# A change to a kernel

A Trainium2 kernel in Tile. Each change is traced through the code before it is run; then its result is given, and at the end why.

## The kernel

This version passes the check below. Parts that the changes do not touch are left out, as marked.

~~~python
from contextlib import ExitStack, contextmanager
from functools import partial
import numpy as np
import concourse.bass as bass
import concourse.tile as tile
from concourse import mybir
from concourse._compat import with_exitstack
from concourse.masks import make_identity
F32 = mybir.dt.float32
I32 = mybir.dt.int32
AF = mybir.ActivationFunctionType
ALU = mybir.AluOpType
AX = mybir.AxisListType
PSUM = bass.MemoryType.PSUM
P = 128
S = 512
D = 256
S2 = 64
NT = S // P
KC = D // P
# ... lines 21 to 26 left out
def _pipeline(units, stages, later=None, pieces=1):
    units = list(units)
# ... lines 29 to 33 left out
        for _ in range(pieces):
# ... lines 35 to 39 left out
def decoder_kernel(ctx: ExitStack, tc: tile.TileContext, a: dict, out: bass.AP):
    nc = tc.nc
    NB = a["x"].shape[0]
    NE = a["mo_w1"].shape[0]
# ... lines 44 to 48 left out
    pe, act, dve, pool, sp = nc.tensor, nc.scalar, nc.vector, nc.gpsimd, nc.sync
    const = ctx.enter_context(tc.tile_pool(name="const", bufs=1))
    ring = ctx.enter_context(tc.tile_pool(name="ring", bufs=8))
    work = ctx.enter_context(tc.tile_pool(name="work", bufs=2))
    pp = {}
    @contextmanager
    def psum(name, s, t, o):
        pool_of = partial(tc.tile_pool, space=PSUM, reuse_waits="tile")
# ... lines 57 to 63 left out
    def phase(name):
        return tc.tile_pool(name=name, bufs=2, side="right", reuse_waits="tile")
    def slot(name):
        return ring.tile([P, SLOT], F32, tag="slot", name=name)
    def s_tile(name):
        return pp["s"].tile([P, 2, 512], F32, tag="s", name=name)
    def t_tile(name):
        return pp["t"].tile([P, 4, P], F32, tag="t", name=name)
    def o_tile(name):
        return pp["o"].tile([P, 512], F32, tag="o", name=name)
    def u_tile(name):
        return t_tile(name).rearrange("p i n -> p (i n)") if pp["one"] else o_tile(name)
# ... lines 76 to 82 left out
    ident = const.tile([P, P], F32, name="ident")
# ... lines 84 to 86 left out
    one = const.tile([1, 1], F32, name="one")
# ... lines 88 to 97 left out
    xs = [const.tile([P, NT, D], F32, name=f"x{b}") for b in range(NB)]
    def load_x(b):
        sp.dma_start(out=xs[b], in_=a["x"][b].rearrange("(i p) d -> p i d", p=P))
    load_x(0)
    def rows(w):
        return w.rearrange("(c p) n -> p c n", p=P)
# ... lines 104 to 115 left out
    sp.dma_start(out=wkT, in_=rows(a["l0_wkT"]))
    sp.dma_start(out=wvT, in_=rows(a["l0_wvT"]))
    sp.dma_start(out=wdown, in_=rows(a["l0_wdown"]))
    sp.dma_start(out=wq0, in_=rows(a["l0_wq"]))
    sp.dma_start(out=wupk[0:64], in_=a["l0_wupk"])
    sp.dma_start(out=wupv[0:64], in_=a["l0_wupv"])
    sp.dma_start(out=fall, in_=a["decay"][0].partition_broadcast(P))
    sp.dma_start(out=rise, in_=a["decay"][S - 1].partition_broadcast(P))
# ... lines 124 to 126 left out
    sp.dma_start(out=decay, in_=a["decay"].rearrange("(i p) n -> p i n", p=P))
    sp.dma_start(out=wo0, in_=rows(a["l0_wo"]))
# ... lines 129 to 132 left out
    sp.dma_start(out=wup, in_=rows(a["ff_wexp"]))
    sp.dma_start(out=wdnT, in_=rows(a["ff_wconT"]))
    upb = const.tile([P, 8], F32, name="upb")
    sp.dma_start(out=upb, in_=a["ff_upb"].rearrange("(c p) -> p c", p=P))
    dnb = const.tile([P, D], F32, name="dnb")
    dnb2 = work.tile([P, D], F32, tag="r", name="dnb2", bufs=1)
    sp.dma_start(out=dnb, in_=a["ff_bcon"].partition_broadcast(P))
    sp.dma_start(out=dnb2, in_=a["ff_dbias"].partition_broadcast(P))
    bo1 = const.tile([P, D], F32, name="bo1")
    sp.dma_start(out=bo1, in_=a["xa_bo"].partition_broadcast(P))
    ctxT = const.tile([P, KC, NB * S2], F32, name="ctxT")
    sp.dma_start(out=ctxT, in_=rows(a["ctxT"]))
    small = const.tile([P, 16], F32, name="small")
    sp.dma_start(out=small, in_=a["small"])
    hmask, rev = small[:, 0:8], small[:, 8:16]
    def transposed(dst, src, width=D):
        for c in range(width // P):
            t = t_tile("tT")
# ... lines 151 to 153 left out
    def x_transposed(b):
        xT = work.tile([P, KC, S], F32, tag="xT", name="xT")
        transposed(xT, xs[b])
        return xT
    def norm_tiles():
        return [work.tile([P, NT, n], F32, tag=tag, name=tag) for tag, n in (("st", 6), ("mv", 2))]
# ... lines 160 to 173 left out
        def scaling(held=lambda instruction: instruction):
# ... lines 175 to 189 left out
    def r_tile():
        return work.tile([P, NT, D], F32, tag="r", name="r", bufs=1)
# ... lines 192 to 214 left out
        return ph.tile([P, 2, n], F32, tag="p", name="p", bufs=bufs)
    def pt_tile(bufs=2):
        return ph.tile([P, 2, NT, P], F32, tag="pt", name="pt", bufs=bufs)
    def col(name, n):
        return work.tile([P, n], F32, tag=name, name=name, bufs=4)
    def masked_softmax(s, p, m, n, scale, sums, at):
        nm = col("nm", 2)
        for j in range(2):
            dve.tensor_tensor_reduce(
# ... lines 224 to 226 left out
                scale=-scale,
# ... lines 228 to 232 left out
        for j in range(2):
            act.activation(
                p[:, j, 0:n], p[:, j, 0:n], AF.Exp,
                bias=nm[:, j : j + 1], scale=-1.0, accum_out=sums[:, at + j : at + j + 1],
# ... lines 237 to 243 left out
    def butterfly_ops(bfly, bias_row, ahead=4):
# ... lines 245 to 275 left out
        waiting, coefs, last = [], 0, None
        for fetch, run, mult in stages():
            waiting.append((fetch and fetch(), run, mult))
            coefs += fetch is not None
            while coefs == ahead:
                w, run, mult = waiting.pop(0)
                if w is not None:
                    last, coefs = w, coefs - 1
                run(*([last] if mult else []))
                yield
        for w, run, mult in waiting:
            last = w if w is not None else last
            run(*([last] if mult else []))
            yield
    live = {}
    def nothing(*_):
        pass
    def l0_prepare(b):
        def turn(c):
            if c == 0:
                live["xT", b] = work.tile([P, KC, S], F32, tag="xT", name="xT")
            t = t_tile("tT")
# ... lines 298 to 300 left out
        def latent():
            xT = live["xT", b]
            latT = work.tile([P, S], F32, tag="lat", name="lat")
# ... lines 304 to 321 left out
    def l0_bank(name):
        return t_tile(name).rearrange("p i n -> p (i n)")
# ... lines 324 to 327 left out
        act.activation(k, s, AF.Identity, bias=aug)
# ... lines 329 to 344 left out
    def l0_maxima(b, g, i):
        q, k = live["q", b, g], live["k", b, g]
        mx = live["mx", b, g]
# ... lines 348 to 352 left out
        def most(heads):
            for h in heads:
                dve.tensor_tensor_reduce(
# ... lines 356 to 358 left out
                    scale=1.0,
# ... lines 360 to 395 left out
        live[name, b, g] = t
    def l0_probs(b, g, kt):
        kr, kf, qf, qr = [live[name, b, g] for name in ("kr", "kf", "qf", "qr")]
        diag = live["diag", b, g]
        keys = slice(kt * P, (kt + 1) * P)
        s2 = [s_tile("s_st") for _ in range(2)]
        heads = [(s2[h // 2][:, h % 2, :], h, slice(32 * h, 32 * h + 32)) for h in range(4)]
        if kt > 0:
            for s, h, r in heads:
                pe.matmul(s[:, 0 : kt * P], lhsT=kf[r, keys], rhs=qr[r, 0 : kt * P], start=True, stop=True)
        if kt < NT - 1:
            for s, h, r in heads:
                pe.matmul(s[:, (kt + 1) * P : S], lhsT=kr[r, keys], rhs=qf[r, (kt + 1) * P : S], start=True, stop=True)
        for s, h, r in heads:
            pe.transpose(s[:, keys], diag[:, kt, h, :], ident)
        pts = []
        for s in s2:
            pt = ph.tile([P, 2, S], F32, tag="pt", name="pt", bufs=2)
            act.activation(pt, s, AF.Exp, scale=1.0 / 16.0)
            pts.append(pt)
        live["pt", b, g, kt] = pts
    def l0_values(b, g, kt):
        pts = live.pop(("pt", b, g, kt))
        if kt == 0:
            live["o", b, g] = o_tile("o_pv")
        v, o = vaug[b % 2], live["o", b, g]
        for h in range(4):
            n = (4 * g + h) * 17
            pe.matmul(
                o[32 * h : 32 * h + 32, :],
                lhsT=v[:, kt, n : n + 32],
                rhs=pts[h // 2][:, h % 2, :],
                start=(kt == 0),
                stop=(kt == NT - 1),
            )
        if kt == NT - 1:
            oT = ph.tile([P, S], F32, tag="oT", name="oT", bufs=1)
            act.copy(oT, live.pop(("o", b, g)))
# ... lines 434 to 436 left out
    def l0_finish(b, g):
        if g == 0:
            live["att", b] = work.tile([P, NT, D], F32, tag="att", name="att")
        oT, att = live.pop(("oT", b, g)), live["att", b]
        t = t_tile("tO")
        for i in range(NT):
            pe.transpose(t[:, i, :], oT[:, i * P : (i + 1) * P], ident)
        t = t.rearrange("p i (h n) -> p i h n", n=32)
        rsum = col("rsum", 16).rearrange("p (i h) -> p i h", i=NT)
        dve.reciprocal(rsum, t[:, :, :, 16])
        dve.tensor_tensor(
            att[:, :, g * 64 : (g + 1) * 64].rearrange("p i (h n) -> p i h n", h=4),
            t[:, :, :, 0:16],
            rsum.unsqueeze(3).to_broadcast([P, NT, 4, 16]),
            ALU.mult,
        )
    def l0_output(b):
        made = {}
        def turn(c):
            if c == 0:
                if b == NB - 1:
                    made["aT"] = work.tile([P, KC, S], F32, tag="xT", name="aT")
# ... lines 459 to 461 left out
            t = t_tile("tT")
            for i in range(NT):
                pe.transpose(t[:, i, :], live["att", b][:, i, c * P : (c + 1) * P], ident)
            act.copy(aT[:, c, :], t.rearrange("p i n -> p (i n)"))
        def product(i2):
# ... lines 467 to 469 left out
            o = t_tile("o_out").rearrange("p (j i) n -> p j (i n)", j=2)
# ... lines 471 to 476 left out
            dve.tensor_tensor(r[:, 2 * i2 : 2 * i2 + 2, :], o, xs[b][:, 2 * i2 : 2 * i2 + 2, :], ALU.add)
            if b == NB - 1:
                statistics(made["norm"], r, (2 * i2, 2 * i2 + 1))
                if i2 == 1:
                    normed(xs[b], r, on_act=True, then=ends, norm=made["norm"])
        def scaled_parts():
# ... lines 483 to 488 left out
            yield
            yield
            statistics(made["norm"], r, (2, 3))
            yield
            ve = work.tile([P, NT], F32, tag="ve", name="ve")
            rs = work.tile([P, NT], F32, tag="rs", name="rs")
            dve.tensor_scalar(ve, mv[:, :, 1], LN_EPS, None, ALU.add)
            pool.tensor_tensor(rs, ve, mhalf, ALU.pow)
            yield
            dve.scalar_tensor_tensor(ve, mv[:, :, 0], -1.0, rs, ALU.mult, ALU.mult)
            yield
            for i in range(NT):
# ... lines 501 to 506 stand in the diff
        pool.memset(mneg, 0.0)
        for n in range(2):
            pool.memset(vaug[n], 1.0)
        scored = slot("scored").rearrange("p (h n) -> p h n", h=4)
        diags = [slot(f"diag{i}").rearrange("p (i h n) -> p i h n", i=NT, h=4) for i in range(2)]
        bias_row = bfly.tile([1, 1024], F32, name="bias_row")
# ... lines 513 to 518 stand in the diff
        with tc.manual_schedule(engines=ALL):
            turn0, turn1, latent, values0, values1 = l0_prepare(0)
            turn0()
            turn1()
            dve.tensor_tensor(wkT, wkT, wvT, ALU.add)
            pool.memset(wlat[:, :, 64:P], 0.0)
            o = o_tile("o_wlat")
            for c in range(KC):
                for k in range(KC):
                    pe.matmul(
                        o[:, c * 64 : (c + 1) * 64],
                        lhsT=wkT[:, k, c * P : (c + 1) * P],
                        rhs=wdown[:, k, :],
                        start=(k == 0),
                        stop=(k == KC - 1),
                    )
            act.copy(wlat[:, :, 0:64], o[:, 0 : KC * 64].rearrange("p (c n) -> p c n", c=KC))
            latent()
            l0_project(*units[0])
            for name in ("kr", "kf"):
                l0_scaled(*units[0], name)
            for i, piece in enumerate((values0, partial(l0_project, *units[1]), values1, nothing)):
                whole(*units[0], i)
                piece()
            l0_query(*units[2])
            l0_most(*units[0])
# ... lines 545 to 551 stand in the diff
                    maxima = [(*units[1], i) for i in range(NT)] + maxima
                ahead = units[n + 3] if n + 3 < len(units) else None
                after = units[n + 1] if n + 1 < len(units) else None
                if g == 0:
                    before = l0_prepare(b + 1) if b + 1 < NB else [nothing] * 5
                turn0, turn1, latent, values0, values1 = before
                turned0, turned1, product0, product1, scaled_parts = output or [nothing] * 4 + [None]
                close = {kt: [] for kt in range(NT)}
                wide = {kt: [] for kt in range(NT)}
                shift_at = 1 if n else 2
                if after:
                    close[shift_at].append(partial(l0_shift, *after))
                if n:
                    close[2].append(partial(l0_finish, *units[n - 1]))
                if ahead:
                    wide[1].append(partial(l0_query, *ahead))
                    wide[2].append(partial(l0_key, *ahead))
                if n == 0:
                    wide[0].append(partial(l0_key, *units[2]))
                    close[0].append(turn0)
                    close[1].append(turn1)
                elif g == 0:
                    wide[0].append(turn0)
                    wide[3].append(turn1)
                elif g == 1:
                    close[0].append(turned0)
                    wide[0].append(latent)
                    wide[3].append(turned1)
                elif g == 2:
                    wide[0].append(product0)
                    wide[3].append(values0)
# ... lines 583 to 594 stand in the diff
                        l0_values(*units[n - 1], NT - 1)
                    for piece in close[kt]:
                        piece()
                    rest[0]()
                    if after and kt == shift_at - 1 and n:
                        l0_most(*after)
                    next(parts, None)
# ... lines 602 to 612 stand in the diff
                        l0_most(*after)
                    if kt == 2 and n and g == 0:
                        output = l0_output(b - 1)
                    if (g, kt) == (2, 0) and scaled_parts:
# ... lines 617 to 707 stand in the diff
            live["pt", b] = ph.tile([P, 8, S], F32, tag="pt", name="pt", bufs=1)
        pt = live["pt", b]
        for c in range(2):
# ... lines 711 to 717 stand in the diff
        for c in range(KC):
# ... lines 719 to 725 stand in the diff
                )
        oT = ph.tile([P, KC, S], F32, tag="oT", name="oT", bufs=1)
        for c in range(KC):
            act.copy(oT[:, c, :], s[:, c, :])
# ... lines 730 to 741 stand in the diff
        for i in range(NT):
            dve.reciprocal(
                rsum[:, i, :].rearrange("p (c r e) -> p c r e", c=KC, r=4),
                sums[:, i, :].rearrange("p (r c e) -> p c r e", c=KC, r=4),
            )
        rx = ph.tile([P, NT, D], F32, tag="rx", name="rx", bufs=1)
        for i2 in range(2):
            t = t_tile("tO")
            for j in range(2):
                i = 2 * i2 + j
                for c in range(KC):
                    pe.transpose(t[:, 2 * j + c, :], oT[:, c, i * P : (i + 1) * P], ident)
            two = slice(2 * i2, 2 * i2 + 2)
            dve.tensor_tensor(
                rx[:, two, :].rearrange("p i (h n) -> p (i h) n", n=16),
                t.rearrange("p i (h n) -> p (i h) n", n=16),
                rsum[:, two, :].rearrange("p i h -> p (i h)").unsqueeze(2).to_broadcast([P, 32, 16]),
                ALU.mult,
            )
            (pool if b else dve).tensor_tensor(rx[:, two, :], rx[:, two, :], xs[b][:, two, :], ALU.add)
        normed(xs[b], rx, on_act=True, then=backs)
    pieces, backs, ends, pluses = [], [], [], []
    def ffn(b):
        xT = turned_x(b, ph.tile([P, KC, S], F32, tag="xF", name="xF", bufs=1))
        made = {}
        def up(f):
            s = o_tile("s_h") if f % 2 else t_tile("s_h").rearrange("p i n -> p (i n)")
            for c in range(KC):
                pe.matmul(
                    s,
                    lhsT=wup[:, c, f * P : (f + 1) * P],
                    rhs=xT[:, c, :],
                    start=(c == 0),
                    stop=(c == KC - 1),
                )
            act.activation(gates[f], s, AF.Gelu, bias=upb[:, f : f + 1])
        def plus():
            made["xb"] = work.tile([P, NT, D], F32, tag="att", name="xb")
            pool.tensor_tensor(made["xb"], xs[b], dnb.unsqueeze(1).to_broadcast([P, NT, D]), ALU.add)
        def down(n):
            if n == 0:
                made["r"] = r_tile()
            xb, r = made["xb"], made["r"]
            i, half = n // 2, n % 2
            i2, j = i // 2, i % 2
            if j == 0 and half == 0:
                made["o"] = (t_tile("o_out").rearrange("p i n -> p (i n)") if i2 else o_tile("o_out")).rearrange(
                    "p (i n) -> p i n", i=2
                )
            for f in range(4 * half, 4 * half + 4):
                pe.matmul(
                    made["o"][:, j, :],
                    lhsT=gates[f][:, i * P : (i + 1) * P],
                    rhs=wdn[:, f, :],
                    start=(f == 0),
                    stop=(f == 7),
                )
            if j == 0 or half == 0:
                return
            two = slice(2 * i2, 2 * i2 + 2)
            dve.tensor_tensor(r[:, two, :], made["o"], xb[:, two, :], ALU.add)
            if i2 == 1:
                normed(xs[b], r, on_act=True, then=ends)
        pluses.append(plus)
# ... lines 806 to 820 stand in the diff
            for j in range(4):
                pe.transpose(t[:, j, :], wdnT[:, j % 2, (f + j // 2) * P : (f + j // 2 + 1) * P], ident)
            act.copy(wdn[:, f : f + 2, :].rearrange("p f n -> p (f n)"), t.rearrange("p j n -> p (j n)"))
        steps_ = [(b, i) for b in range(NB) for i in range(NT)]
        turn0, turn1, product0, product1, _ = unfinished
        def some(n):
            for _ in range(n):
                if pieces:
                    pieces.pop(0)()
# ... lines 830 to 865 stand in the diff
                l0x_back(b - 1)
            some(2)
            if i == 0:
                l0x_values(b - 1)
            if n < len(steps_):
# ... lines 871 to 890 stand in the diff
    def big_tile(name, bufs=1):
        return ph.tile([P, 8, S], F32, tag="big", name=name, bufs=bufs)
    dram = ctx.enter_context(tc.tile_pool(name="dram", bufs=1, space=bass.MemoryType.DRAM))
    rows_in = dram.tile([NE * REGION, ROW], F32, name="rows_in")
    total = dram.tile([NB * S + P, D], F32, name="total")
    keep = ctx.enter_context(tc.tile_pool(name="routing", bufs=1))
    inumbers = keep.tile([P, NB * NT + NE], I32, name="inumbers")
    numbers = keep.tile([P, NB * NT + NE], F32, name="numbers")
    tokens_at = keep.tile([P, NB * NT + 1], F32, name="tokens_at")
    pool.iota(inumbers[:, 0 : NB * NT + 1], pattern=[[P, NB * NT + 1]], base=0, channel_multiplier=1)
    dve.tensor_copy(tokens_at, inumbers[:, 0 : NB * NT + 1])
    zero = keep.tile([P, ROW], F32, name="zero")
# ... lines 903 to 905 left out
    for n in range(NE * REGION // (NT * P)):
        sp.dma_start(out=fills[n], in_=zero.unsqueeze(1).to_broadcast([P, NT, ROW]))
    def l1_turn(b, c):
        if c == 0:
            live["xT", b] = work.tile([P, KC, S], F32, tag="xT", name="xT")
        t = t_tile("tT")
        for i in range(NT):
            pe.transpose(t[:, i, :], xs[b][:, i, c * P : (c + 1) * P], ident)
        act.copy(live["xT", b][:, c, :], t.rearrange("p i n -> p (i n)"))
    def l1_latent(b):
        xT = live["xT", b]
        latT = work.tile([P, S], F32, tag="lat", name="lat")
        o = t_tile("o_lat").rearrange("p i n -> p (i n)")
        for k in range(KC):
            pe.matmul(o, lhsT=wkdT[:, k, :], rhs=xT[:, k, :], start=(k == 0), stop=(k == KC - 1))
        act.copy(latT, o)
        live["lat", b] = latT
    def l1_query(b, c):
        s = live["qk_of", b, c] = s_tile("s_q")
        for kc in range(KC):
            pe.matmul(
                s[:, 0, :],
                lhsT=wqT[:, kc, c * P : (c + 1) * P],
                rhs=live["xT", b][:, kc, :],
# ... lines 930 to 932 left out
    def l1_key(b, c):
        s = live["qk_of", b, c]
        pe.matmul(s[:, 1, :], lhsT=wkuT[:, c * P : (c + 1) * P], rhs=live["lat", b], start=True, stop=True)
    def l1_rope(b, c):
        s = live.pop(("qk_of", b, c))
        qk = ph.tile([P, 2, S], F32, tag="qk", name="qk")
        other = turned[:, c % 2]
        dve.tensor_tensor(other, s, cs[:, 1, :].unsqueeze(1).to_broadcast([P, 2, S]), ALU.mult)
        dve.tensor_tensor(qk, s, cs[:, 0, :].unsqueeze(1).to_broadcast([P, 2, S]), ALU.mult)
# ... lines 942 to 945 left out
    def l1_v(b, c):
        latT = live["lat", b]
        t = t_tile("t_v")
        for j in range(NT):
            pe.matmul(
                t[:, j, :], lhsT=latT[:, j * P : (j + 1) * P], rhs=wvuT[:, c * P : (c + 1) * P], start=True, stop=True
            )
        v = ph.tile([P, NT, P], F32, tag="vc", name="vc")
        act.copy(v, t)
        live["v", b, c] = v
    units = [(b, c) for b in range(NB) for c in range(8)]
# ... lines 957 to 959 left out
    def scaled(p, sums, n):
        rsum = col("rsum", 4)
        dve.reciprocal(rsum[:, 0:2], sums[:, 0:2])
# ... lines 963 to 966 left out
    def l1_scores(b, c):
        qk = live["qk", b, c]
        for m in range(3):
            if m == 0:
                ss = [t_tile("s_sc").rearrange("p i n -> p (i n)") for _ in range(2)]
            else:
                s = s_tile("s_sc")
                ss = [s[:, j, :] for j in range(2)]
            p = live["p", b, c, m] = ph.tile([P, 2, sum(i + 1 for i in GROUPS[m]) * P], F32, tag=f"p{m}", name="p")
            for i, at in zip(GROUPS[m], starts(m)):
                n = (i + 1) * P
                for j in range(2):
                    h = 64 * j
                    pe.matmul(
                        ss[j][:, at : at + n],
# ... lines 982 to 986 left out
                live["s", b, c, i] = [s[:, at : at + n] for s in ss], p[:, :, at : at + n], col("sums", 2), col("nm", 2)
        del live["qk", b, c]
    def l1_maxima(b, c, i):
        ss, p, _, nm = live["s", b, c, i]
        for j in range(2):
            dve.tensor_tensor_reduce(
# ... lines 993 to 995 left out
                scale=-1.0 / 8.0,
# ... lines 997 to 1001 left out
    def l1_exps(b, c, i, heads=(0, 1)):
        _, p, sums, nm = live["s", b, c, i]
# ... lines 1004 to 1007 left out
    def l1_scaling(b, c, i):
        _, p, sums, _ = live.pop(("s", b, c, i))
# ... lines 1010 to 1015 left out
    def l1_transposes(b, c, m):
        p = live.pop(("p", b, c, m))
        pt = pt_tile(bufs=3)
# ... lines 1019 to 1025 left out
    def l1_values(b, c):
        v = live.pop(("v", b, c))
        o = o_tile("o_pv")
        for m in BEHIND:
            pt = live.pop(("pt", b, c, m))
# ... lines 1031 to 1045 left out
    def l1_out(b):
# ... lines 1047 to 1057 left out
        def added(i2):
            two = slice(2 * i2, 2 * i2 + 2)
# ... lines 1060 to 1066 left out
        def scale(i2):
# ... lines 1068 to 1081 left out
    with phase("l1_self") as ph, tc.manual_schedule(engines=ALL):
# ... lines 1083 to 1089 left out
        output, kept = [], nothing
        for n in range(len(units) + 1):
# ... lines 1092 to 1143 left out
            if behind:
                kept = l1_values(*behind)
                if behind[1] == 7:
                    output = l1_out(behind[0])
# ... lines 1148 to 1163 left out
        sp.dma_start(out=dst, in_=rows(a[name]))
    NC2 = NB * S2
    HALF = (S + S2) // 2
# ... lines 1167 to 1179 left out
    def l1x_context_values(b):
# ... lines 1181 to 1183 left out
        both = work.tile([P, S], F32, tag="lat", name="both")
# ... lines 1185 to 1190 left out
    def l1x_share(b):
        live["xT", b] = work.tile([P, KC, S], F32, tag="xT", name="xT")
        for c in range(KC):
            t = t_tile("tT")
# ... lines 1195 to 1197 left out
    def l1x_project(b, c, what):
        xT = live["xT", b]
# ... lines 1200 to 1227 left out
    def l1x_scores(b, c, i):
        q, k = live["q", b, c], live["k", b, c]
        p = p_tile(S + S2, bufs=4)
        sums = col("sums", 4)
        nm = col("nm", 2)
        ss = [s_tile("s_sc")[:, :, 0:HALF] for _ in range(2)]
# ... lines 1234 to 1243 left out
    def l1x_exps(b, c, i):
        ss, p, sums, nm = live.pop(("s", b, c, i))
# ... lines 1246 to 1250 left out
    def l1x_scaling(b, c, i):
        p, sums = live["p", b, c, i]
        scaled(p, sums, S + S2)
    def l1x_transposes(b, c, i, meanwhile):
        p, _ = live.pop(("p", b, c, i))
        p = p.rearrange("p j n -> p (j n)")
        if i == 0:
            live["pt", b, c] = pts[c % 2], ph.tile([P, S], F32, tag="pt2", name="pt2")
        pt, pt2 = live["pt", b, c]
# ... lines 1260 to 1263 left out
        for j, copy in ((0, dve.tensor_copy), (1, act.copy)):
# ... lines 1265 to 1268 left out
    def l1x_values(b, c):
        o = o_tile("o_pv")
        pt, pt2 = live.pop(("pt", b, c))
# ... lines 1272 to 1283 left out
    def l1x_out(b):
# ... lines 1285 to 1295 left out
        def fresh():
            return work.tile([P, NT, 6], F32, tag="st", name="st"), work.tile([P, NT, 2], F32, tag="mv", name="mv")
        def scale(dst, src, norm, rs, two):
# ... lines 1299 to 1303 left out
        def product(i2):
# ... lines 1305 to 1312 left out
            two = slice(2 * i2, 2 * i2 + 2)
# ... lines 1314 to 1330 left out
    sp.dma_start(out=gb[:, 0, :], in_=a["mo_gamma"].rearrange("(c p) -> p c", p=P))
    sp.dma_start(out=gb[:, 1, :], in_=a["mo_beta"].rearrange("(c p) -> p c", p=P))
    rw = keep.tile([P, KC, NE], F32, name="rw")
    sp.dma_start(out=rw, in_=rows(a["mo_rwT"]))
# ... lines 1335 to 1349 left out
    def e_tile(name):
        return work.tile([P, NT, NE], F32, tag=name, name=name, bufs=1)
    def e_col(name):
        return work.tile([P, NT], F32, tag=name, name=name, bufs=1)
# ... lines 1354 to 1359 left out
        xnT = work.tile([P, KC, S], F32, tag="xT", name="xnT")
# ... lines 1361 to 1387 left out
        act.activation(pr, pr, AF.Exp, scale=1.0 / 1.5)
# ... lines 1389 to 1404 left out
        rest = e_tile("rest")
# ... lines 1406 to 1409 left out
        pr, (picks, rest) = live.pop(("pr", b)), live.pop(("picks", b))
        picks.append(greatest(e_tile("pick1"), rest))
        picked = work.tile([P, NT + 1, NE], F32, tag="both", name="both", bufs=1)
        pool.memset(picked[:, NT, :], 0.0)
        both, z = picked[:, 0:NT, :], live["z", b]
# ... lines 1415 to 1421 left out
        tiles = picked.rearrange("p i e -> p (i e)")
# ... lines 1423 to 1447 left out
        at = steps[:, 0 : ETILES : every]
# ... lines 1449 to 1488 left out
    tables_rows = ctx.enter_context(tc.tile_pool(name="rows", bufs=1))
# ... lines 1490 to 1505 left out
        tiles, pairs, cum, more = e_vec("tiles"), e_vec("pairs"), e_vec("cum2"), e_vec("more")
# ... lines 1507 to 1531 left out
        at, _, size = where[n]
# ... lines 1533 to 1539 left out
        sp.dma_start(out=xr, in_=by_tile[bass.ds(m, size)].rearrange("i p d -> p i d"))
        sp.dma_start(out=w1, in_=a["mo_w1"][bass.ds(e, 1)].rearrange("o (c p) n -> p (o c) n", p=P))
        sp.dma_start(out=w2, in_=a["mo_w2"][bass.ds(e, 1)].rearrange("o (f p) n -> p (o f) n", p=P))
# ... lines 1543 to 1561 left out
        _, w1, _, _ = live["load", n]
# ... lines 1563 to 1581 left out
        _, mine, size = where[n]
        h = live.pop(("h", n))
        xr, _, w2, cells = live.pop(("load", n))
# ... lines 1585 to 1619 left out
        steps_ = [(b, c, i) for b in range(NB) for c in range(4) for i in range(NT)]
        aside = {}
# ... lines 1622 to 1680 left out
    ph = ctx.enter_context(phase("l1_experts"))
# ... lines 1682 to 1690 left out
        sp.dma_start(out=halves[b], in_=total[b * S : (b + 1) * S, :].rearrange("(p i) d -> p i d", p=P))
# ... lines 1692 to 1704 left out
    rope = np.stack([np.tile(cos.T, (2, 1)), np.tile(sin.T, (2, 1))])
    p = np.arange(P)
    causal = np.zeros((P, S), f)
# ... lines 1708 to 1717 left out
    ctx = i["ctx_1024"].reshape(-1, D)
# ... lines 1719 to 1773 left out
~~~

## The check

Each version is built for the chip and then run in the instruction-level simulator with its race detector on. The run must end, and the outputs must be finite and agree with the reference within bounds. A version can fail by a data race, a semaphore race, a deadlock, NaN or inf, wrong values, a read of memory that it has not written, or a refusal by the build. The simulator fills memory that was never written with NaN and refuses most reads of bytes that still belong to an earlier tile. Tile gives a tile its slot at its first write; tiles of one tag take their slots in the order in which the code first writes them, while other ready work may be reordered; a deadlock over slots is found when the kernel is built.

## Change 1, to the kernel above

~~~diff
--- before.py
+++ after.py
@@ -501,6 +501,90 @@
                 act.activation(xs[b][:, i, :], r[:, i, :], AF.Identity, bias=ve[:, i : i + 1], scale=rs[:, i : i + 1])
                 yield
         return [partial(turn, 0), partial(turn, 1), partial(product, 0), partial(product, 1), scaled_parts]
+    def turn_piece(b, c):
+        if c == 0:
+            live["xT", b] = work.tile([P, KC, S], F32, tag="xT", name="xT")
+        t = t_tile("tT")
+        for i in range(NT):
+            pe.transpose(t[:, i, :], xs[b][:, i, c * P : (c + 1) * P], ident)
+        act.copy(live["xT", b][:, c, :], t.rearrange("p i n -> p (i n)"))
+    def turned_x(b, xT=None):
+        if xT is None:
+            xT = work.tile([P, KC, S], F32, tag="xT", name="xT")
+        for c in range(KC):
+            t = t_tile("tT")
+            for i in range(NT):
+                pe.transpose(t[:, i, :], xs[b][:, i, c * P : (c + 1) * P], ident)
+            act.copy(xT[:, c, :], t.rearrange("p i n -> p (i n)"))
+        return xT
+    def l0x_mask(b):
+        bias = early.tile([P, NT, S2], F32, tag="bias", name="bias")
+        sp.dma_start(out=bias.bitcast(I32), in_=a["mask"][b].rearrange("(i p) k -> p i k", p=P))
+        live["bias", b] = bias
+    def l0x_bias(b):
+        bias = live["bias", b]
+        dve.tensor_scalar(bias, bias.bitcast(I32), 1.0, 4.0e9, ALU.subtract, ALU.mult)
+    def l0x_spread(b, c, bd):
+        pool.tensor_tensor(
+            bd,
+            ctxT[:, c, b * S2 : (b + 1) * S2].unsqueeze(1).to_broadcast([P, 8, S2]),
+            hmask.unsqueeze(2).to_broadcast([P, 8, S2]),
+            ALU.mult,
+        )
+        live["bd", b, c] = bd
+    def l0x_keys(b):
+        bd = ph.tile([P, KC, 8, S2], F32, tag="bd", name="bd")
+        for c in range(KC):
+            l0x_spread(b, c, bd[:, c])
+        l0x_mask(b)
+        l0x_bias(b)
+    def l0x_scores(b, i, p=None, by=None):
+        xT, bias = live["xT", b], live["bias", b]
+        ss = [s_tile("s_xs") for _ in range(2)]
+        for c in range(KC):
+            for r in range(4):
+                quarter = slice(32 * r, 32 * r + 32)
+                pe.matmul(
+                    ss[r // 2][:, r % 2, c * P : (c + 1) * P],
+                    lhsT=xT[quarter, c, i * P : (i + 1) * P],
+                    rhs=live["bd", b, c][quarter, 2 * r : 2 * r + 2].rearrange("p h k -> p (h k)"),
+                    start=True,
+                    stop=True,
+                )
+        if p is None:
+            p = ph.tile([P, 16, S2], F32, tag="p", name="p", bufs=4)
+        mx = col("mx16", 16)
+        live["p", b, i] = p
+        def add(j):
+            dve.tensor_tensor(
+                p[:, 8 * j : 8 * j + 8].rearrange("p (r h) k -> p r h k", r=2),
+                ss[j][:, :, 0 : 2 * P].rearrange("p r (h k) -> p r h k", k=S2),
+                bias[:, i, :].unsqueeze(1).unsqueeze(1).to_broadcast([P, 2, 4, S2]),
+                ALU.add,
+            )
+        def less():
+            dve.tensor_reduce(mx, p, AX.X, ALU.max)
+            (by or pool).tensor_tensor(p, p, mx.unsqueeze(2).to_broadcast([P, 16, S2]), ALU.subtract)
+        if by is None:
+            add(0)
+            add(1)
+            less()
+            return None
+        return [partial(add, 0), lambda: (add(1), less())]
+    def l0x_exps(b, i):
+        act.activation(live["p", b, i], live["p", b, i], AF.Exp, scale=0.25)
+    def l0x_sums(b, i):
+        if i == 0:
+            live["sums", b] = early.tile([P, NT, 16], F32, tag="sums16", name="sums")
+        dve.tensor_reduce(live["sums", b][:, i, :], live["p", b, i], AX.X, ALU.add)
+    def l0x_context(b):
+        for j in range(2):
+            sp.dma_start(
+                out=live["v2"][64 * j : 64 * (j + 1), b % 2, :, 16 * j : 16 * (j + 1)],
+                in_=a["ctx"][b * S2 : (b + 1) * S2, :].rearrange("k (h two n) -> k h two n", two=2, n=16)[:, :, j, :],
+            )
+    opened = ExitStack()
+    early = opened.enter_context(tc.tile_pool(name="early", bufs=2))
     with tc.tile_pool(name="bfly", bufs=1, side="right") as bfly, phase("l0_self") as ph, psum("a", 3, 1, 1):
         vaug = [ph.tile([P, NT, 288], F32, name=f"vaug{n}", bufs=1) for n in range(2)]
         mneg = ph.tile([P, NT, P], F32, name="mneg", bufs=1)
@@ -513,6 +597,11 @@
         sp.dma_start(out=bias_row, in_=a["ff_bexp"].rearrange("(o n) -> o n", o=1))
         butterfly = butterfly_ops(bfly, bias_row)
         units = [(b, g) for b in range(NB) for g in range(4)]
+        def bias_sum():
+            o = l0_bank("o_bias")
+            for f in range(8):
+                pe.matmul(o[:, f : f + 1], lhsT=bias_row[0:1, f * P : (f + 1) * P], rhs=one, start=True, stop=True)
+            dve.tensor_tensor(upb, o[:, 0:8], upb, ALU.add)
         def whole(b, g, i):
             for part in l0_maxima(b, g, i):
                 part()
@@ -545,7 +634,7 @@
             l0_shift(*units[0])
             for name in ("qf", "qr"):
                 l0_scaled(*units[0], name)
-            output, parts = None, iter(())
+            output, parts, waiting = None, iter(()), []
             for n, (b, g) in enumerate(units):
                 maxima = [(*units[n + 2], i) for i in range(NT)] if n + 2 < len(units) else []
                 if n == 0:
@@ -583,12 +672,22 @@
                 else:
                     wide[0].append(product1)
                     wide[3].append(values1)
+                cb = n + 2 - len(units)
+                if cb == -1:
+                    wide[1].append(partial(turn_piece, 0, 0))
+                    wide[2].append(partial(turn_piece, 0, 1))
+                elif cb == 0:
+                    wide[1].append(partial(turn_piece, 1, 0))
+                    wide[2].append(partial(turn_piece, 1, 1))
+                elif cb == 1:
+                    wide[1].append(bias_sum)
                 scalings = {0: ("kr",), 1: ("kf",), 2: ("qf", "qr"), 3: ()} if n else {0: ("kr",), 1: ("kf",), 2: (), 3: ("qf", "qr")}
                 for kt in range(NT):
                     rest = l0_maxima(*maxima.pop(0)) if maxima else [nothing, nothing]
-                    last = n + 2 >= len(units)
-                    if last:
-                        l0_probs(b, g, kt)
+                    if cb >= 0:
+                        if kt % 2 == 0:
+                            both = slot("px").rearrange("p (i h k) -> p i h k", i=2, k=S2)
+                        rest = l0x_scores(cb, kt, both[:, kt % 2], dve if cb == 0 else pool)
                     if kt:
                         l0_values(b, g, kt - 1)
                     elif n:
@@ -602,11 +701,36 @@
                     if after:
                         for name in scalings[kt]:
                             l0_scaled(*after, name)
-                    if not last:
-                        l0_probs(b, g, kt)
+                    if waiting:
+                        l0x_exps(*waiting.pop())
+                    l0_probs(b, g, kt)
                     for piece in wide[kt]:
                         piece()
                     rest[1]()
+                    if cb == -2 and kt == 2:
+                        l0x_mask(0)
+                    elif cb == -1 and kt == 0:
+                        bd = vaug[0].rearrange("p i n -> p (i n)")[:, 0 : KC * S].rearrange("p (c h k) -> p c h k", c=KC, k=S2)
+                        l0x_spread(0, 0, bd[:, 0])
+                        l0x_bias(0)
+                        l0x_mask(1)
+                    elif cb == -1 and kt == 1:
+                        l0x_spread(0, 1, bd[:, 1])
+                        live["v2"] = work.tile([P, 2, 8, 32], F32, tag="lat", name="v2")
+                        pool.memset(live["v2"], 0.0)
+                        l0x_context(0)
+                        l0x_context(1)
+                    elif cb == 0:
+                        if kt < KC:
+                            tag = ("q", "k")[kt]
+                            bd = ph.tile([P, S], F32, tag=tag, name="bd", bufs=(3, 2)[kt])
+                            l0x_spread(1, kt, bd.rearrange("p (h k) -> p h k", k=S2))
+                        if kt == 0:
+                            l0x_bias(1)
+                    if cb == 1:
+                        l0x_sums(0, kt)
+                    if cb >= 0:
+                        waiting.append((cb, kt))
                     if n == 0:
                         whole(*maxima.pop(0))
                     if after and kt == shift_at - 1 and not n:
@@ -617,91 +741,18 @@
                         parts = scaled_parts()
                     for _ in range((3, 4, 1, 2)[kt]):
                         next(butterfly, None)
+                    if cb == -1 and kt == NT - 1:
+                        for _ in butterfly:
+                            pass
                 if n == 0:
                     pool.tensor_tensor(dnb, dnb, dnb2, ALU.add)
             l0_values(*units[-1], NT - 1)
             l0_finish(*units[-1])
             for _ in parts:
                 pass
+            l0x_exps(*waiting.pop())
             unfinished = l0_output(NB - 1)
-            for _ in butterfly:
-                pass
-        o = o_tile("o_bias")
-        for f in range(8):
-            pe.matmul(o[:, f : f + 1], lhsT=bias_row[0:1, f * P : (f + 1) * P], rhs=one, start=True, stop=True)
-        dve.tensor_tensor(upb, o[:, 0:8], upb, ALU.add)
     ctx.enter_context(psum("b", 2, 3, 1))
-    wqT = slot("wqT").rearrange("p (c n) -> p c n", c=KC)
-    kd_ku = slot("kd_ku")
-    wkdT = kd_ku[:, 0:256].rearrange("p (c n) -> p c n", c=KC)
-    wkuT = kd_ku[:, 256:1280]
-    wvuT = slot("vu")[:, 0:1024]
-    tabs = slot("tabs")
-    cs = tabs[:, 0:1024].rearrange("p (t n) -> p t n", t=2)
-    causal = tabs[:, 1024:1536]
-    def weights_of_layer_1():
-        sp.dma_start(out=wqT, in_=rows(a["at_wqT"]))
-        sp.dma_start(out=wkdT, in_=rows(a["at_wkdT"]))
-        sp.dma_start(out=wkuT, in_=a["at_wkuT"])
-        sp.dma_start(out=wvuT, in_=a["at_wvuT"])
-        sp.dma_start(out=cs[:, 0, :], in_=a["rope"][0])
-        for h in range(0, P, 32):
-            sp.dma_start(out=cs[h : h + 32, 1, :], in_=a["rope"][1][h ^ 32 : (h ^ 32) + 32, :])
-        sp.dma_start(out=causal, in_=a["causal"])
-    def turned_x(b, xT=None):
-        if xT is None:
-            xT = work.tile([P, KC, S], F32, tag="xT", name="xT")
-        for c in range(KC):
-            t = t_tile("tT")
-            for i in range(NT):
-                pe.transpose(t[:, i, :], xs[b][:, i, c * P : (c + 1) * P], ident)
-            act.copy(xT[:, c, :], t.rearrange("p i n -> p (i n)"))
-        return xT
-    def l0x_keys(b):
-        bd = ph.tile([P, KC, 8, S2], F32, tag="bd", name="bd")
-        for c in range(KC):
-            pool.tensor_tensor(
-                bd[:, c],
-                ctxT[:, c, b * S2 : (b + 1) * S2].unsqueeze(1).to_broadcast([P, 8, S2]),
-                hmask.unsqueeze(2).to_broadcast([P, 8, S2]),
-                ALU.mult,
-            )
-        mi = ph.tile([P, NT, S2], I32, tag="mi", name="mi")
-        sp.dma_start(out=mi, in_=a["mask"][b].rearrange("(i p) k -> p i k", p=P))
-        bias = ph.tile([P, NT, S2], F32, tag="bias", name="bias")
-        dve.tensor_scalar(bias, mi, 1.0, 4.0e9, ALU.subtract, ALU.mult)
-        live["bd", b], live["bias", b] = bd, bias
-    def l0x_scores(b, i):
-        xT, bd, bias = live["xT", b], live["bd", b], live["bias", b]
-        if i == 0:
-            live["sums", b] = ph.tile([P, NT, 16], F32, tag="sums", name="sums")
-        ss = [s_tile("s_xs") for _ in range(2)]
-        for c in range(KC):
-            for r in range(4):
-                quarter = slice(32 * r, 32 * r + 32)
-                pe.matmul(
-                    ss[r // 2][:, r % 2, c * P : (c + 1) * P],
-                    lhsT=xT[quarter, c, i * P : (i + 1) * P],
-                    rhs=bd[quarter, c, 2 * r : 2 * r + 2].rearrange("p h k -> p (h k)"),
-                    start=True,
-                    stop=True,
-                )
-        p = ph.tile([P, 16, S2], F32, tag="p", name="p", bufs=4)
-        mx = col("mx16", 16)
-        for j, s in enumerate(ss):
-            dve.tensor_tensor(
-                p[:, 8 * j : 8 * j + 8].rearrange("p (r h) k -> p r h k", r=2),
-                s[:, :, 0 : 2 * P].rearrange("p r (h k) -> p r h k", k=S2),
-                bias[:, i, :].unsqueeze(1).unsqueeze(1).to_broadcast([P, 2, 4, S2]),
-                ALU.add,
-            )
-        dve.tensor_reduce(mx, p, AX.X, ALU.max)
-        pool.tensor_tensor(p, p, mx.unsqueeze(2).to_broadcast([P, 16, S2]), ALU.subtract)
-        live["p", b, i] = p
-    def l0x_exps(b, i):
-        act.activation(live["p", b, i], live["p", b, i], AF.Exp, scale=0.25)
-    def l0x_sums(b, i):
-        dve.tensor_reduce(live["sums", b][:, i, :], live["p", b, i], AX.X, ALU.add)
     def l0x_transposes(b, i):
         pf = live.pop(("p", b, i)).rearrange("p h k -> p (h k)")
         if i == 0:
@@ -711,7 +762,7 @@
             t = t_tile("tP")
             for h in range(4):
                 pe.transpose(t[:, h, :], pf[:, (4 * c + h) * P : (4 * c + h + 1) * P], ident)
-            act.copy(pt[:, 4 * c : 4 * c + 4, i * P : (i + 1) * P], t)
+            (dve.tensor_copy if b == 0 and c else act.copy)(pt[:, 4 * c : 4 * c + 4, i * P : (i + 1) * P], t)
     def l0x_values(b):
         pt = live.pop(("pt", b))
         s = s_tile("s_xpv")
@@ -719,7 +770,7 @@
             for r in range(4):
                 pe.matmul(
                     s[32 * r : 32 * r + 32, c, :],
-                    lhsT=v2[b % 2][:, 4 * c + r, :],
+                    lhsT=live["v2"][:, b % 2, 4 * c + r, :],
                     rhs=pt[:, 2 * r + c, :],
                     start=True,
                     stop=True,
@@ -730,12 +781,6 @@
         live["oT", b] = oT
         if b + 2 < NB:
             l0x_context(b + 2)
-    def l0x_context(b):
-        for j in range(2):
-            sp.dma_start(
-                out=v2[b % 2][64 * j : 64 * (j + 1), :, 16 * j : 16 * (j + 1)],
-                in_=a["ctx"][b * S2 : (b + 1) * S2, :].rearrange("k (h two n) -> k h two n", two=2, n=16)[:, :, j, :],
-            )
     def l0x_back(b):
         oT, sums = live.pop(("oT", b)), live.pop(("sums", b))
         rsum = ph.tile([P, NT, 16], F32, tag="rsum16", name="rsum16")
@@ -806,15 +851,6 @@
         pieces.extend(partial(up, f) for f in range(8))
         pieces.extend(partial(down, n) for n in range(2 * NT))
     with phase("l0_context_ffn") as ph, tc.manual_schedule(engines=ALL):
-        v2 = [ph.tile([P, 8, 32], F32, name=f"v2{n}", bufs=1) for n in range(2)]
-        for n in range(2):
-            pool.memset(v2[n], 0.0)
-            l0x_context(n)
-        l0x_keys(0)
-        live["xT", 0] = turned_x(0)
-        more = [slot(f"gate{n}") for n in range(2)]
-        gates = [more[f // 4][:, f % 4 * S : (f % 4 + 1) * S] for f in range(8)]
-        weights_of_layer_1()
         wdn = ph.tile([P, 8, D], F32, tag="wdn", name="wdn", bufs=1)
         def wdn_piece(f):
             t = t_tile("tW")
@@ -830,36 +866,55 @@
         def run(queue):
             if queue:
                 queue.pop(0)()
-        for n, aside in enumerate((None, turn0, turn1, product0)):
-            l0x_scores(*steps_[n])
-            if aside is not None:
-                aside()
-            l0x_exps(*steps_[n])
-        for n in range(NT):
-            l0x_sums(*steps_[n])
+        for n, aside in enumerate((nothing, turn0, turn1, nothing)):
             l0x_transposes(*steps_[n])
-        l0x_keys(1)
-        live["xT", 1] = turned_x(1)
+            aside()
+        product0()
         l0x_values(0)
-        for f in range(0, 8, 2):
-            wdn_piece(f)
-        l0x_scores(*steps_[NT])
+        product1()
         l0x_back(0)
-        product1()
-        l0x_exps(*steps_[NT])
+        l0x_sums(1, 0)
+        l0x_transposes(1, 0)
+        for n in range(1, NT - 1):
+            for f in range(4 * n - 4, 4 * n, 2):
+                wdn_piece(f)
+            l0x_sums(1, n)
+            l0x_transposes(1, n)
+        l0x_keys(2)
+        live["xT", 2] = turned_x(2)
         run(backs)
-        ffn(0)
-        run(pluses)
-        for n in range(NT + 1, len(steps_) + 3):
+        more = [slot(f"gate{n}") for n in range(2)]
+        gates = [more[f // 4][:, f % 4 * S : (f % 4 + 1) * S] for f in range(8)]
+        for n in range(2 * NT, len(steps_) + 3):
             b, i = n // NT, n % NT
-            early = b == 1 or n == 2 * NT
-            if i == 2 and b > 1:
+            if n == 3 * NT:
+                wqT = slot("wqT").rearrange("p (c n) -> p c n", c=KC)
+                kd_ku = slot("kd_ku")
+                wkdT = kd_ku[:, 0:256].rearrange("p (c n) -> p c n", c=KC)
+                wkuT = kd_ku[:, 256:1280]
+                wvuT = slot("vu")[:, 0:1024]
+                tabs = slot("tabs")
+                cs = tabs[:, 0:1024].rearrange("p (t n) -> p t n", t=2)
+                causal = tabs[:, 1024:1536]
+                sp.dma_start(out=wqT, in_=rows(a["at_wqT"]))
+                sp.dma_start(out=wkdT, in_=rows(a["at_wkdT"]))
+                sp.dma_start(out=wkuT, in_=a["at_wkuT"])
+                sp.dma_start(out=wvuT, in_=a["at_wvuT"])
+                sp.dma_start(out=cs[:, 0, :], in_=a["rope"][0])
+                for h in range(0, P, 32):
+                    sp.dma_start(out=cs[h : h + 32, 1, :], in_=a["rope"][1][h ^ 32 : (h ^ 32) + 32, :])
+                sp.dma_start(out=causal, in_=a["causal"])
+            first = n == 2 * NT
+            if i == 2:
                 run(backs)
             if n < len(steps_):
                 l0x_scores(b, i)
             if n <= len(steps_):
                 l0x_sums(*steps_[n - 1])
                 l0x_transposes(*steps_[n - 1])
+            if first:
+                ffn(0)
+                run(pluses)
             if i == 1:
                 run(ends)
             if i == 1 and b > 1:
@@ -871,20 +926,20 @@
                 l0x_exps(b, i)
             if i == 2 and b + 1 < NB:
                 live["xT", b + 1] = turned_x(b + 1)
-            some(1 if early else 2)
+            some(2)
             if i == 0 and b + 1 < NB:
-                l0x_keys(b + 1)
-            elif i == 1 and b == 1:
                 l0x_keys(b + 1)
             if i == 3:
                 run(pluses)
             if i == 2 and b > 1:
                 ffn(b - 1)
+        some(2)
+        run(ends)
         run(pluses)
-        run(ends)
         while pieces:
             run(pieces)
         run(ends)
+    opened.close()
     turned = slot("turned").rearrange("p (two j n) -> p two j n", two=2, j=2)
     woT1 = slot("woT1").rearrange("p (c n) -> p c n", c=8)
     sp.dma_start(out=woT1, in_=rows(a["at_woT"]))
~~~

### Trace

1. Hunks in order.
 - 501: moves `turned_x` and several `l0x_*` helpers ahead of the self phase. Adds `turn_piece` (work tag "xT"), `early` (tags "bias" and "sums16", bufs=2), and `l0x_scores` with an outside `p`.
 - 513: `bias_sum` uses a "t" bank, `bias_row` and `upb`.
 - 545, 583, 602: the scores of batches 0 and 1 go inside the last self units, with `px` slots, `vaug[0]` as `bd`, tags "q" and "k" as `bd`, and tag "lat" as `v2`.
 - 617: drains `butterfly` at `cb == -1`; removes the later weight loads and old helpers.
 - 711, 719, 730: the copy engine and the `v2` indexing.
 - 806, 830: a new prologue of the context phase; the loop now starts at `2 * NT`; gates and layer-1 weights move.
 - 871: `some(2)`, a new tail, `opened.close()`.

2. Helper shapes. `v2` is [P,2,8,32], 512 floats, the size of `latT`. `both` is 2·16·64 = 2048 floats, as is the gate view of 4·512. `vaug[0]` has 4·288 = 1152 floats and `bd` takes 1024. All fit.

3. Is `vaug[0]` still read when `l0x_spread(0, 0, ...)` writes it? `units` ends at batch NB-1, taken as 3 (NB's value is not printed). Batch 3 reads `vaug[1]`. The last read of `vaug[0]` is `l0_values(*units[n - 1], NT - 1)` at kt=0 of (3,0), where cb is -2. The write is at cb=-1, later and on the same tracked tile. Closed.

4. Tags "q" and "k". At cb=0 the last query and key were issued at n=len-4. `bd` in "q" (3 bufs) replaces q of units[len-3], whose scaling ended two units earlier. `bd` in "k" (2 bufs) replaces k of units[len-2], scaled during cb=-1. The hidden q and k tiles are assumed to have the same bufs. No later reader is printed.

5. "xT" order (2 bufs): xT(2), xT(3), then xT(0) at cb=-1, xT(1) at cb=0, aT(3), xT(2) again. aT replaces xT(0) after the cb=0 scores. The new xT(2) replaces xT(1) after the cb=1 scores. Each writer follows the last reader. The non-last aT is in left-out lines.

6. PSUM in the self phase: s has 3 tiles of two banks. Scores take A and B; `rest[0]()` reads A before `l0_probs`, which takes C and then A. `rest[1]()` then frees B. The next scores take B and C, and C is freed by the `pt` activation. No engine waits on something issued behind it. The row tiles r=0..3 each go to their own bank, so the row-tile restriction that the Trainium skill's PSUM page gives is kept.

7. Exps and sums. `waiting` holds (cb, kt), popped one kt later. (0,3) is popped at cb=1 kt=0, before `l0x_sums(0, kt)` reaches kt=3. (1,3) is popped after the loop. `l0x_sums(1, 0)`, (1,1) and (1,2) come in the prologue, and (1,3) at n=8 through `steps_[n - 1]`. `wdn_piece` gets f=0,2 and then 4,6. All are covered.

8. `bias_sum` at cb=1 kt=1 follows the butterfly drain at cb=-1 kt=3, so `bias_row` is final. `upb` is next read by `up` later. `v2` is zeroed on pool and then receives the DMAs, ordered as accesses of one tile.

9. The slot ring: four `px` tiles, then the gates, then the layer-1 weights at n=12. The earlier slot tiles are left out, so no verdict rests on this. With NB taken as 4, no later mask or context load stands behind the weight loads on SP at n=12.

10. FFN queue in the new loop. `ffn` appends 8 ups and 8 downs, 16 pieces. Each trip calls `some(2)` twice: once after `l0x_back`, once where `some(1 if early else 2)` stood. That is 4 a trip.
 - n=8: `ffn(0)` is appended before the first `some`; ups 0-3.
 - n=9: `run(ends)` takes the entry from `product1`; ups 4-7.
 - n=10: downs 0-3, then `ffn(1)` is appended. xF (bufs=1) is free, since all ups of batch 0 are issued.
 - n=11: downs 4-7; `ends` gains batch 0.
 - n=12, 13: ups of batch 1; `ends` of batch 0 runs at n=13.
 - n=14, 15: downs of batch 1; `ffn(2)` is appended at n=14.
 - n=16, 17: ups of batch 2; `ends` of batch 1 runs at n=17.
 - n=18: downs 0-3 of batch 2; `ffn(3)` is appended.

11. Does the tail finish batch 2 before its `run(ends)`? With NB taken as 4, the loop has 11 trips, 44 pieces; `some(2)` makes 46. Batches 0 to 2 need 48. The extra two are downs 4 and 5 of batch 2, where j=0, so both return before the add. `normed(..., then=ends)` is reached only at down 7. `ends` is therefore empty and `run(ends)` does nothing.

12. Check against the passing count: trips n=5..8 took 3 each and n=9 took 4, giving 16. Trips 11..14 and 15..18 gave 16 each. There batch 2 was complete at n=18, and the tail's two `run(ends)` took batches 2 and 3. The counting rule holds on the old code.

13. Continue the new tail. `run(pluses)` makes xb for batch 3. `while pieces` issues downs 6 and 7 of batch 2 (`ends` gains batch 2), then ups and downs of batch 3 (`ends` gains batch 3). The last `run(ends)` does `queue.pop(0)()` once, which is batch 2. The entry of batch 3 stays in the list, and no later printed line empties it. So the step that carries batch 3's normalised FFN result into `xs[3]` is never emitted. With another NB, trips are 4·NB-5 and the shortfall is again 2.

14. `r` has bufs=1. Batch 3's down 3 writes a new `r` on DVE while batch 2's deferred end, a reader of the old one, is issued later. If that end is ACT work only (`on_act=True`), ACT can reach it, since the gelus before it need only PE, and DVE then goes on. If the end also holds DVE work, DVE would wait on itself. The body of `scaling` is left out, so this stays a possibility.

15. Weighing. The unrun end of batch 3 follows from printed counts on every schedule. `xs[3]` keeps the finite cross-attention result, and layer 1 reads it without error. A slot deadlock over `r` would come earlier, but depends on unseen lines. The forecast is finite, wrong outputs for the last batch, with the deadlock as second choice.

Verdict before the run: it gives wrong values (chance of passing: 6 in 100).

### Result

The version deadlocked.

~~~text
DeadlockException: Deadlock detected!
Tile r_9362 (needed by I-9380, InstTensorTensor from kernel.py::847) is waiting for a slot of tag 'r' (without tag= or offset=, a tile's tag is its name) of pool 'work' (bufs=1); all of that tag's slots are held by r_9264.
Tile o_pv_9729 (needed by I-9730, InstMatmult from kernel.py::1090) is waiting for a slot of tag 'o' of pool 'ps_ob' (bufs=1); all of that tag's slots are held by o_out_9363.
Tile q1_k1_18294 (needed by I-18299, InstDMACopy from kernel.py::1219) is waiting for a slot of tag 'slot' of pool 'ring' (bufs=8); all of that tag's slots are held by kd_ku_7686, tabs_7688, turned_9421, v1_k2_18295, v2_o_18296, vu_7687, woT1_9422, wqT_7685.
If the tiles on a line above must be live at the same time, raise bufs= for their tag or give some of them another tag.
  line 1825, in kernel: with tile.TileContext(nc) as tc:
~~~

## Trying a fix

Steps 11, 13 and 14 found this, the deadlock as second choice. The tile r_9362 is the last batch's, held off by r_9264 of the batch before it, likely through DVE work in its late end; the 'o' and 'slot' lines follow. The tail needs four pieces before `run(ends)`.

~~~diff
--- before.py
+++ after.py
@@ -934,5 +934,5 @@
             if i == 2 and b > 1:
                 ffn(b - 1)
-        some(2)
+        some(4)
         run(ends)
         run(pluses)
~~~

With NB taken as 4, the loop's 44 pieces and 4 more make 48, so down 7 of batch 2 fills `ends` and its reader of `r` is issued before batch 3 writes a new one. The last `run(ends)` then takes batch 3's entry. Downs 4 to 7 use the `xb` and `r` already made. The remaining risk is a fault in the moved scores or left-out lines that the deadlock hid; it weighs little. Chance of passing: 88 in 100.

The patched version passed the check.

The run confirms that `some(4)` before `run(ends)` clears the slot deadlock, and the patched version gave right values; it was not run on a chip. "Likely through DVE work" was a guess at left-out lines that no run tested. The patch cures the fault. It keeps all of the change and gives up only having no more than two pieces of batch 2 before the tail's first `run(ends)`. No other printed place needs mending.

## Why change 1 failed

With `bufs=1`, the old tile's last use must be issued where no engine has to pass the next tile's first write to reach it. That rule comes from the tag's single slot and the manual order. Before the change, with NB taken as 4, batch 2's downs were complete at n=18, so the tail's first `run(ends)` found its entry and issued that use before batch 3's first add. After the change that `run(ends)` found the list empty, and the use was issued only after batch 3's pieces. Which engine queue closed the cycle lies in left-out lines.

On a chip. The build stops while the instructions are being ordered, so no program exists and nothing reaches a chip.

The trace in hindsight. Step 14 found the exact place and then softened it: "ACT can reach it, since the gelus before it need only PE, and DVE then goes on". It assumed that only gelus stand ahead of batch 2's end. Batch 3's `normed(xs[b], r, on_act=True, then=ends)` is also issued before the final `run(ends)`, and any ACT work it holds on the new `r` would wait for that tile's adds. Neither an ACT-only end nor a free ACT queue was established.

With NB taken as 4, steps 10 to 12 count correctly: 44 pieces, 46 after `some(2)`, 48 needed. Step 13's lost end of batch 3 follows from one `run(ends)` facing two entries, but its effect was not run, because the build stops first. The patched version has neither fault: the tail's first `run(ends)` takes batch 2's end and the last takes batch 3's. Step 15 ranked wrong values over a slot deadlock that, if present, must come first.

To carry over. When a change shifts how many queued pieces each trip issues, recheck for every tag, above all one with `bufs=1`, that the deferred last use of the old tile can be reached without any engine having to pass the first write of the tile that takes its slot. Issuing that use before the write is the simple way to be sure. Check this at the tail too, where a pop from an empty list does nothing.
